# A change to a kernel

A Trainium2 kernel in raw Bass for eight cores. Each change is traced through the code before it is run; then its result is given, and at the end why.

## The inputs

From the reference program:

~~~python
kernel_name = 'mk_lm_tower_d2_tok_ids2048_r4_9e42ef'
~~~

The reference program's inputs, by name, type and shape, before any split over the cores:

~~~text
x: int32 [4, 512]
L0_tok_ts_w: float32 [129]
L0_tok_pos_w: float32 [1023]
L0_attn_wq_a: float32 [384, 512]
L0_attn_q_norm_w: float32 [384]
L0_attn_wq_b: float32 [3072, 384]
L0_attn_wkv_a: float32 [192, 512]
L0_attn_kv_norm_w: float32 [128]
L0_attn_wkv_b: float32 [4096, 128]
L0_attn_wo: float32 [512, 2048]
L0_ffn_w_gate_up: float32 [2816, 512]
L0_ffn_w_down: float32 [512, 1408]
L1_attn_wq: float32 [512, 512]
L1_attn_wk: float32 [512, 256]
L1_attn_wv: float32 [512, 256]
L1_attn_wo: float32 [512, 512]
L1_ffn_c_fc: float32 [512, 2048]
L1_ffn_c_proj: float32 [512, 2048]
~~~

## The kernel

This version passes the check below. Parts that the changes do not touch are left out, as marked.

~~~python
from contextlib import ExitStack
import numpy as np
import concourse.bass as bass
from concourse import mybir
F32 = mybir.dt.float32
F32R = mybir.dt.float32r
BF16 = mybir.dt.bfloat16
I32 = mybir.dt.int32
ALU = mybir.AluOpType
ACT = mybir.ActivationFunctionType
AX = mybir.AxisListType.X
P = 128
NCORES = 8
S = 512
D = 512
TT = S // P
NT = TT
KT = D // P
QT = TT // 2
NH = 16
LORA = 128
QLORA = 384
QK = QLORA // P
ROPE = 64
QKV0 = QLORA + LORA + ROPE
SCALE0 = float(LORA + ROPE) ** -0.5
# ... lines 27 to 30 left out
PAIRS, HALVES, HALF = NH // 2, NH, S // 2
# ... lines 32 to 40 left out
C_ROPEQ, C_ALL = C_N, C_N + 2 * S
def constants(half):
# ... lines 43 to 46 left out
    pos = np.arange(S, dtype=np.float32)
    inv = (1.0 / 10000.0 ** (np.arange(0, ROPE, 2, dtype=np.float32) / ROPE)).astype(np.float32)
    ang = (pos[:, None] * inv[None, :]).astype(np.float32)
    cos, sin = np.cos(ang), np.sin(ang)
    c[:, C_ROPEQ:C_ROPEQ + S] = np.concatenate([cos] * 4, 1).T
    c[:, C_ROPEQ + S:C_ALL] = np.concatenate([sin, -sin] * 2, 1).T
    k = np.concatenate([cos, cos, -sin, sin], 1).reshape(TT, P, 2 * ROPE)
    c[:, C_ROPEK:C_ROPEK + TT * 2 * ROPE] = k.transpose(1, 0, 2).reshape(P, -1)
# ... lines 55 to 57 left out
    t = np.concatenate([np.repeat(cos, 2, 1), np.stack([-sin, sin], -1).reshape(S, HD)], 1)
# ... lines 59 to 65 left out
def small_rows(ts_w, q_norm_w, kv_norm_w, following):
# ... lines 67 to 69 left out
    c[:, S_QN:S_QN + QK] = q_norm_w.reshape(QK, P).T
# ... lines 71 to 73 left out
    c[:, S_EXT:S_EXT + NT * 4] = np.concatenate([following.reshape(NT * 4, 32).T] * 4, 0).view(np.float32)
    return c
def tower_kernel(nc, a, out):
    ctx = ExitStack()
    with ctx:
        def sb(name, shape, dt=F32, c=ctx, side="left"):
            return c.enter_context(nc.sbuf_tensor(name, shape, dt, side=side))
# ... lines 81 to 88 left out
        PS = ctx.enter_context(nc.psum_tensor("PS", [P, 8, 512], F32))
        H = sb("H", [P, NT, D])
        CST = sb("CST", [P, C_N])
# ... lines 92 to 96 left out
        LNS = sb("LNS", [P, 9, NT])
# ... lines 98 to 102 left out
        TSC, QNW, KVW = SML[:, S_TS:S_TS + PASSES], SML[:, S_QN:S_QN + QK], SML[:, S_KV:S_KV + 1]
        EXT = SML[:, S_EXT:S_EXT + NT * 4].bitcast(I32)
        GRP, ID32 = SML[:, S_GRP:S_GRP + 1], SML[:, S_ID32:S_ID32 + 32]
        QNS = sb("QNS", [P, QK], F32)
# ... lines 107 to 112 left out
        def barrier(eng, clears=False):
# ... lines 114 to 123 left out
        wqk_scr = nc.dram_tensor("wqk_scr", [NH, P, QK, LORA], F32, kind="Internal").ap()
        TOK = sb("TOK", [P, NT, D])
# ... lines 126 to 128 left out
        WVO = sb("WVO", [P, NH - NT, D], c=arena_w)
        def head_out_weights(h):
            if TOK_HEAD <= h < TOK_HEAD + NT:
                return TOK[:, h - TOK_HEAD, :]
            return WVO[:, h if h < TOK_HEAD else h - NT, :]
# ... lines 134 to 137 left out
        WQKE = sb("WQKE", [P, 2, QK, LORA], F32, arena_l, "right")
        WA = sb("WA", [P, KT, QKV0], F32, arena_l, "right")
        QH, QLO, CH_, CLO, KH, KLO, VH, VLO, NOP = 0, 3, 6, 7, 8, 9, 10, 11, 12
        arena_h = ExitStack()
        OPS = sb("OPS", [P, NOP, S], F32R, arena_h)
        WQ = sb("WQ", [P, 2, QK, P], F32, arena_h)
        WH = sb("WH", [P, 2, QK, P], F32R, arena_h)
        WL = sb("WL", [P, 2, QK, P], F32R, arena_h)
        WR = sb("WR", [P, 2, QK, P], F32, arena_h)
        WRH = sb("WRH", [P, 2, QK, P], F32R, arena_h)
        WRL = sb("WRL", [P, 2, QK, P], F32R, arena_h)
        TRIG = sb("TRIG", [P, 2, S], F32, arena_h)
        PARTS = 2
        SPAN = 4 * S // PARTS
        with ExitStack() as ar:
            XB = sb("XB", [P, S], I32, ar)
            EXTF = sb("EXTF", [P, NT * 4], F32, ar)
            BITS = sb("BITS", [P, 2, 4 * S], I32, ar)
            EXB = sb("EXB", [P, 2, 4 * S], BF16, ar)
            MSK = sb("MSK", [P, PASSES, 4 * S], BF16, ar)
            POSW = sb("POSW", [P, S + D - P], F32, ar)
# ... lines 159 to 165 left out
            SSQ = sb("SSQ", [P, NT, 2], F32, ar)
            MSQ = sb("MSQ", [P, NT, 2], F32, ar)
            RMS = sb("RMS", [P, NT, 2], F32, ar)
            KR = sb("KR", [P, 2, 2, ROPE], F32, ar)
            QL = sb("QL", [P, 2, QLORA], F32, ar)
            CN = sb("CN", [P, 2, LORA], F32, ar)
            KP = sb("KP", [P, 2, 2 * ROPE], F32, ar)
# ... lines 173 to 176 left out
        mask_used = early_sem("mask_used"); h_ready = early_sem("h_ready")
# ... lines 178 to 189 left out
        trig_loaded = sem("trig_loaded"); rh_ready = sem("rh_ready"); rl_ready = sem("rl_ready"); qn_ps = sem("qn_ps")
        wh_ready = sem("wh_ready"); wl_ready = sem("wl_ready"); qp_ps = sem("qp_ps")
        QK_BANK, VO_BANK, RAW_BANK, ROPE_BANK, TURN_BANK0, XT_BANK0 = 2, 3, 4, 5, 6, 7
        HIS, LOS = QK + 3, QK + 2
        RAW_Q, RAW_C = PS[:, RAW_BANK, 0:QLORA], PS[:, RAW_BANK, QLORA:QLORA + LORA]
        RAW_K, KP_TURNED = PS[:, ROPE_BANK, 0:ROPE], PS[:, ROPE_BANK, P:2 * P]
# ... lines 196 to 215 left out
        def split_weights(eng, h):
# ... lines 217 to 220 left out
            eng.tensor_scalar(WH[:, u, :, :], WQ[:, u, :, :], 1.0, 1.0, ALU.mult, ALU.mult).then_inc(wh_ready, 1)
            eng.wait_ge(wh_ready, h + 1)
            eng.tensor_tensor(WL[:, u, :, :], WQ[:, u, :, :], WH[:, u, :, :].bitcast(F32), ALU.subtract)\
               .then_inc(wl_ready, 1)
        def split_rope_weights(eng, p):
            u = p % 2
            eng.wait_ge(wr_loaded[u], 16 * (p // 2 + 1))
            if p >= 2:
                eng.wait_ge(qp_ps, 2 * p - 2)
            eng.tensor_scalar(WRH[:, u, :, :], WR[:, u, :, :], 1.0, 1.0, ALU.mult, ALU.mult).then_inc(rh_ready, 1)
            eng.wait_ge(rh_ready, p + 1)
            eng.tensor_tensor(WRL[:, u, :, :], WR[:, u, :, :], WRH[:, u, :, :].bitcast(F32), ALU.subtract)\
               .then_inc(rl_ready, 1)
        def e_sync(eng):
# ... lines 235 to 237 left out
            eng.dma_start(POSW[:, :], bass.AP(a["pos_w"].tensor, 0, [[1, P], [1, S + D - P]])).then_inc(s_pos, 16)
            eng.dma_start(CST[:, :], a["consts"][:, 0:C_N]).then_inc(s_const, 16)
            w_load(eng, 3)
            eng.dma_start(WA[:, :, :], a["waT"].rearrange("(k p) n -> p k n", p=P)).then_inc(s_wa, 16)
            for h in range(NH):
                w_store(eng, h)
                if h + W0_AHEAD < NH:
                    w_load(eng, h + W0_AHEAD)
# ... lines 246 to 258 stand in the diff
            def value_low(n):
                eng.wait_ge(hi_ready, HIS * (n + 1))
                f = OPS[:, :, n * P:(n + 1) * P]
                eng.tensor_tensor(f[:, VLO, :], CN[:, n % 2, :], f[:, VH, :].bitcast(F32), ALU.subtract).then_inc(vlo_ready, 1)
            def rstd(n):
                eng.wait_ge(ln_var_ready, n + 1)
                eng.tensor_tensor(LNS[:, LRSTD, n:n + 1], LNS[:, LSQ, n:n + 1], NHALF[:, 0:1], ALU.pow).then_inc(ln_ready, 1)
            def rms(n):
                eng.wait_ge(ssq_ready, 2 * n + 2)
                eng.tensor_scalar(MSQ[:, n, :], SSQ[:, n, :], 1e-6, 1.0, ALU.add, ALU.mult).then_inc(msq_ready, 1)
                eng.wait_ge(msq_ready, n + 1)
                eng.tensor_tensor(RMS[:, n, :], MSQ[:, n, :], NHALF[:, 0:2], ALU.pow).then_inc(rms_ready, 1)
            rstd(0)
            rstd(1)
            rms(0)
            value_low(0)
            rstd(2)
# ... lines 276 to 283 stand in the diff
            for h in range(2):
                split_weights(eng, h)
            value_low(3)
        def e_act(eng):
            def exponent(n):
                if n >= 2:
                    eng.wait_ge(mask_ready, (n - 1) * PASSES)
# ... lines 291 to 293 left out
            def weights(*heads):
                for h in heads:
                    u = h % 2
                    eng.wait_ge(wqk_ps, h + 1)
                    if h >= 2:
                        eng.wait_ge(wqk_out[u], 16 * (h // 2))
                    eng.activation(flat(WQKE[:, u, :, :]), PS[:, QK_BANK, 0:QLORA], ACT.Copy).then_inc(wqk_sb, 1)
                    eng.wait_ge(wvo_ps, h + 1)
                    eng.activation(head_out_weights(h), PS[:, VO_BANK, :], ACT.Copy, scale=KVW).then_inc(wvo_sb, 1)
            def xnt(n):
# ... lines 304 to 306 left out
                eng.activation(flat(XNT[:, n % 2, :, :]), PS[:, XT_BANK0, :], ACT.Copy).then_inc(xt_ready, 1)
# ... lines 308 to 313 left out
            def latents(n):
# ... lines 315 to 318 left out
                eng.activation(CN[:, n % 2, :], RAW_C, ACT.Copy, scale=RMS[:, n, 0:1]).then_inc(latent_ready, 1)
                eng.activation(QL[:, n % 2, :], RAW_Q, ACT.Copy, scale=RMS[:, n, 1:2]).then_inc(latent_ready, 1)
            def high(n):
                f = OPS[:, :, n * P:(n + 1) * P]
                eng.wait_ge(kt_ps, n + 1)
                eng.activation(f[:, KH, :], KP_TURNED, ACT.Copy).then_inc(hi_ready, 1)
                for k in range(QK):
                    eng.activation(f[:, QH + k, :], PS[:, TURN_BANK0, k * P:(k + 1) * P], ACT.Copy, scale=QNS[:, k:k + 1])\
                       .then_inc(hi_ready, 1)
                eng.activation(f[:, CH_, :], C_TURNED, ACT.Copy, scale=KVW).then_inc(hi_ready, 1)
                eng.activation(f[:, VH, :], CN[:, n % 2, :], ACT.Copy).then_inc(hi_ready, 1)
            eng.dma_start(XB[:, :], a["x"].to_broadcast([P, S])).then_inc(s_ids, 16)
            exponent(0)
            weights(0)
            exponent(1)
            weights(1)
            weights(2)
            exponent(2)
            weights(3)
            weights(4)
# ... lines 339 to 342 left out
            weights(5)
# ... lines 344 to 346 left out
            weights(6)
            squares(1)
            latents(1)
            weights(7)
            high(1)
            xnt(2)
            weights(8, 9)
            squares(2)
            latents(2)
            xnt(3)
# ... lines 357 to 362 stand in the diff
            weights(14)
            high(3)
            weights(15)
        def e_dve(eng):
            def table_parts():
                k = 0
                for part in range(3):
# ... lines 370 to 375 left out
                    if part < 2:
                        eng.tensor_tensor(TSR[:, part, :], src, TSF[:, part, :], ALU.subtract).then_inc(s_tab, 1)
# ... lines 378 to 382 left out
            def expo(n):
                if n >= 2:
                    eng.wait_ge(exb_ready, PARTS * (n - 1))
                for r in range(4):
                    eng.tensor_scalar(BITS[:, n % 2, r * S:(r + 1) * S].bitcast(F32), XB[:, :], EXTF[:, 4 * n + r:4 * n + r + 1],
                                      None, ALU.subtract).then_inc(diff_ready, 1)
# ... lines 389 to 392 left out
            def masks(n, q0, q1):
                for q in range(q0, q1):
# ... lines 395 to 398 left out
                    eng.tensor_scalar(MSK[:, q, :], EXB[:, n % 2, :], GRP, float(BPP * q),
                                      ALU.subtract, ALU.is_equal).then_inc(mask_ready, 1)
            def add_pos(n):
# ... lines 402 to 404 left out
                eng.tensor_tensor(H[:, n, :], PS[:, n % 2, :], POSW[:, n * P:n * P + D], ALU.add).then_inc(h_ready, 1)
            def moments(n):
                eng.wait_ge(h_ready, n + 1)
# ... lines 408 to 411 left out
                eng.tensor_scalar(LNS[:, LSQ, n:n + 1], MV[:, n, 1:2], 1e-5, None, ALU.add).then_inc(ln_var_ready, 1)
            def norm(n):
# ... lines 414 to 416 left out
                eng.tensor_scalar(XN[:, n % 2, :], H[:, n, :], MV[:, n, 0:1], LNS[:, LRSTD, n:n + 1], ALU.subtract, ALU.mult)\
                   .then_inc(xn_ready, 1)
            def rope_key(n):
# ... lines 420 to 425 left out
                ropek = CST[:, C_ROPEK + n * 2 * ROPE:C_ROPEK + (n + 1) * 2 * ROPE]
                eng.tensor_tensor(KR[:, u, 0, :], RAW_K, ropek[:, 0:ROPE], ALU.mult).then_inc(kr_done, 1)
                eng.tensor_tensor(KR[:, u, 1, 0:32], RAW_K[:, 32:64], ropek[:, ROPE:ROPE + 32], ALU.mult).then_inc(kr_done, 1)
                eng.tensor_tensor(KR[:, u, 1, 32:64], RAW_K[:, 0:32], ropek[:, ROPE + 32:2 * ROPE], ALU.mult).then_inc(kr_done, 1)
                eng.wait_ge(kr_done, n * 3 + 3)
                for r in range(2):
                    eng.tensor_tensor(KP[:, u, r * ROPE:(r + 1) * ROPE], KR[:, u, 0, :], KR[:, u, 1, :],
                                      ALU.add).then_inc(kp_ready, 1)
            def low(n):
                f = OPS[:, :, n * P:(n + 1) * P]
                eng.wait_ge(hi_ready, HIS * n + 1)
                eng.tensor_tensor(f[:, KLO, :], KP_TURNED, f[:, KH, :].bitcast(F32), ALU.subtract).then_inc(lo_ready, 1)
                eng.wait_ge(hi_ready, HIS * n + QK + 2)
                for k in range(QK):
                    eng.scalar_tensor_tensor(f[:, QLO + k, :], PS[:, TURN_BANK0, k * P:(k + 1) * P], QNS[:, k:k + 1],
                                             f[:, QH + k, :].bitcast(F32), ALU.mult, ALU.subtract).then_inc(lo_ready, 1)
                eng.scalar_tensor_tensor(f[:, CLO, :], C_TURNED, KVW, f[:, CH_, :].bitcast(F32),
                                         ALU.mult, ALU.subtract).then_inc(lo_ready, 1)
# ... lines 444 to 476 left out
            moments(2)
            masks(3, 4, 6)
            norm(2)
            masks(3, 6, PASSES)
            rope_key(1)
            low(1)
            add_pos(3)
# ... lines 484 to 490 stand in the diff
            def weights(*heads):
                for h in heads:
                    u = h % W0_AHEAD
                    eng.wait_ge(w_loaded[u], 48 * (h // W0_AHEAD) + 48)
                    if h:
                        eng.wait_ge(wqk_sb, h)
                    for k in range(QK):
                        mm = eng.matmul(PS[:, QK_BANK, k * P:(k + 1) * P], WQN[:, u, k * P:(k + 1) * P], WKV[:, u, 0, :],
                                        start=True, stop=True)
                    mm.then_inc(wqk_ps, 1)
                    if h:
                        eng.wait_ge(wvo_sb, h)
                    eng.matmul(PS[:, VO_BANK, :], WKV[:, u, 1, :], WOT[:, u, :], start=True, stop=True).then_inc(wvo_ps, 1)
            def buckets(n, q0, q1):
                for q in range(q0, q1):
                    eng.wait_ge(mask_ready, n * PASSES + q + 1)
                    if q == 0 and n >= 2:
                        eng.wait_ge(h_ready, n - 1)
                    for part in range(3):
                        for r in range(4):
                            mm = eng.matmul(PS[32 * r:32 * r + 32, n % 2, :], TAB[:, part, q, :],
                                            MSK[:, q, r * S:(r + 1) * S],
# ... lines 513 to 536 left out
            def turn(n):
# ... lines 538 to 544 left out
                for k in range(QK):
                    mm = eng.transpose(PS[:, TURN_BANK0, k * P:(k + 1) * P], QL[:, u, k * P:(k + 1) * P], ident)
                mm.then_inc(kt_ps, 1)
            weights(0)
# ... lines 549 to 551 left out
            weights(1)
            buckets(0, 3, PASSES)
            weights(2)
            buckets(1, 0, 2)
            weights(3)
            buckets(1, 2, PASSES)
            xt(0)
            weights(4)
# ... lines 560 to 564 left out
            weights(5)
# ... lines 566 to 568 left out
            weights(6)
            for k in range(KT):
                buckets(3, k, k + 1)
                raw(1, k)
            weights(7)
            buckets(3, KT, PASSES)
            turn(1)
            xt(2)
# ... lines 577 to 583 stand in the diff
            weights(13, 14)
            turn(3)
            weights(15)
        arena_l.close()
        def pipeline(step, lag):
            for n in range(NT + lag):
                step(n, n % 2, lambda d: 0 <= n + d < NT)
# ... lines 591 to 611 left out
        def ring_load(eng, i):
# ... lines 613 to 616 left out
            elif i < NATURAL:
                t, c = divmod(i - T1, 2)
                src = a["w_down"].rearrange("(p t) k -> t p k", p=P)[t][:, c * CUT:(c + 1) * CUT]
            elif i < NATURAL + KT * 4:
                k, c = divmod(i - NATURAL, 4)
# ... lines 622 to 634 left out
        def sum_load(eng, i):
# ... lines 636 to 638 left out
            if i < SUMS // 2:
                k, c = divmod(i, FF // D)
# ... lines 641 to 684 left out
        def piece_rows(i):
            j = i - NATURAL
            if j < KT * 4:
                k, c = divmod(j, 4)
# ... lines 689 to 696 left out
        def weight_round(eng, i):
            eng.wait_ge(fw_mul, i - NATURAL + 1)
            eng.tensor_scalar(piece_rows(i)[1], FW[:, i % RING, 0:ring_cols(i)], MAGIC, MAGIC, ALU.add, ALU.subtract)\
# ... lines 700 to 702 left out
                return range(0)
            return range(NATURAL + MULS * (h - MULS_AT), NATURAL + MULS * (h + 1 - MULS_AT))
        def weight_dve(eng, h, j):
            if h < SCALE_AT:
                weight_peak(eng, PEAKS * h + j)
            elif h == SCALE_AT and j == 0:
                weight_scales(eng)
# ... lines 710 to 720 stand in the diff
            PR = sb("PR", [P, TT, S], F32, ar)
            PTH = sb("PTH", [P, TT, S], F32R, ar)
            PTL = sb("PTL", [P, TT, S], F32R, ar)
            OTH = sb("OTH", [P, 2, S], F32R, ar)
            OTL = sb("OTL", [P, 2, S], F32R, ar)
            VOH = sb("VOH", [P, 2, D], F32R, ar)
            VOL = sb("VOL", [P, 2, D], F32R, ar)
# ... lines 728 to 741 left out
        def piece_load(eng, i):
# ... lines 743 to 745 left out
            if i < PIECES // 2:
                k, c = divmod(i, 2)
# ... lines 748 to 753 left out
        def mean_dve(eng):
            eng.wait_ge(mean_ps, 1)
            sums = PS[:, 4, 0:SUMS].rearrange("p (w i) -> p w i", w=2)
            eng.tensor_reduce(WSUM[:, :], sums, AX, ALU.add).then_inc(mean_ready, 1)
# ... lines 758 to 761 left out
        def piece_round(eng, i):
# ... lines 763 to 766 left out
            eng.tensor_scalar(w, w, WSC[:, scale:scale + 1], MAGIC, ALU.mult, ALU.add).then_inc(piece_rounded, 1)
# ... lines 768 to 771 left out
        def piece_out(eng, i):
# ... lines 773 to 778 left out
            eng.activation(q, GW[:, i % GRING, :], ACT.Copy, bias=-MAGIC).then_inc(piece_used, 1)
        qn_hi = sem("qn_hi"); qp_prod = sem("qp_prod"); qp_sum = sem("qp_sum"); qp_hi = sem("qp_hi")
        qn_ready = sem("qn_ready"); qp_ready = sem("qp_ready")
# ... lines 782 to 786 left out
        SB, PTB, QB = 4, 6, 7
        HALF_AHEAD, ROTATIONS = 3, 5
        def tile_at(u, i):
            return (SB + 1 - u, 0) if i == 2 else (SB + u, P if i == 1 else 0)
        def rope_psum(j):
            return PS[:, 1 + j if j < HALF_AHEAD else QB, 0:HALF]
        def halves_by(h):
            return min(HALVES, HALF_AHEAD + h)
        def rope_stack(j, e):
            p, i = divmod(j, 2)
            return QPS[:, 2 * (p % 2) + e, i * HALF:(i + 1) * HALF]
        def rows_of(e):
            return slice(e * ROPE, (e + 1) * ROPE)
        def out_part(part):
# ... lines 801 to 806 stand in the diff
            eng.tensor_tensor(VOL[:, u, :], head_out_weights(h), VOH[:, u, :].bitcast(F32), ALU.subtract).then_inc(ready, 1)
        def a_sync(eng):
            for h in range(NH):
                if h == 2:
                    for u in range(2):
                        eng.wait_ge(wqk_out[u], 16 * (NH // 2))
                if h >= 2:
                    eng.wait_ge(wl_ready, h - 1)
                    head_weights(eng, h % 2, h)
                if h % 2 == 0 and h // 2 + 2 < PAIRS:
                    eng.wait_ge(rl_ready, h // 2 + 1)
# ... lines 818 to 820 left out
        def a_pool(eng):
# ... lines 822 to 825 left out
            for h in range(NH):
# ... lines 827 to 833 left out
                    split_weights(eng, h + 2)
                if h % 2 == 0 and h // 2 + 2 < PAIRS:
                    split_rope_weights(eng, h // 2 + 2)
            for n in range(2):
                rstd_pool(eng, n, MV, f_moments_ready, f_var_ready, f_rstd_ready)
                fx_norm_pool(eng, n)
        def a_dve(eng):
# ... lines 841 to 863 stand in the diff
                eng.tensor_reduce(NMX[:, u, i:i + 1], PS[:, bank, col:col + (i + 1) * P], AX, ALU.max, negate=True)\
                   .then_inc(max_ready, 1)
            def tile_recip(h, u, i):
                eng.wait_ge(p_ready, h * TT + i + 1)
                eng.reciprocal(RSUM[:, u, i:i + 1], SUM[:, u, i:i + 1]).then_inc(rs_ready, 1)
            def turned_low(h, u, i):
                eng.wait_ge(pt_hi, h * 3 + i)
                if i == 1:
                    eng.tensor_tensor(PTL[:, 0, 0:P], PS[:, PTB, 0:P], PTH[:, 0, 0:P].bitcast(F32), ALU.subtract)
                col = P if i == 1 else 0
                eng.tensor_tensor(PTL[:, 0:i + 1, i * P:(i + 1) * P],
                                  PS[:, PTB, col:col + (i + 1) * P].rearrange("p (k q) -> p k q", q=P),
                                  PTH[:, 0:i + 1, i * P:(i + 1) * P].bitcast(F32), ALU.subtract).then_inc(pt_ready, 1)
            def head_out(h, u, part=None):
# ... lines 878 to 894 stand in the diff
                tile_recip(h, u, 1)
                tile_recip(h, u, 2)
                if h:
                    head_out(h - 1, 1 - u)
                weight_dve(eng, h, 1)
# ... lines 900 to 922 stand in the diff
            for t in range(2):
                attention_residual(eng, t)
            head_out(NH - 1, 1, 1)
            for i in head_muls(NH - 1):
                weight_round(eng, i)
            fx_dve(eng, 0)
        def a_act(eng):
# ... lines 930 to 939 stand in the diff
                    eng.activation(PTH[:, 0, 0:P], PS[:, PTB, 0:P], ACT.Copy)
                col = P if i == 1 else 0
                eng.activation(PTH[:, 0:i + 1, i * P:(i + 1) * P],
                               PS[:, PTB, col:col + (i + 1) * P].rearrange("p (k q) -> p k q", q=P), ACT.Copy).then_inc(pt_hi, 1)
            def tile_exp(h, u, i):
                bank, col = tile_at(u, i)
                if i == 0 and h:
                    eng.wait_ge(pt_ps, h * 3)
                eng.wait_ge(max_ready, h * TT + max(i, 1) + 1)
                eng.activation(PR[:, i, 0:(i + 1) * P], PS[:, bank, col:col + (i + 1) * P], ACT.Exp,
                               bias=NMX[:, u, i:i + 1], accum_out=SUM[:, u, i:i + 1]).then_inc(p_ready, 1)
            def weights_high(h, u):
                eng.activation(VOH[:, u, :], head_out_weights(h), ACT.Copy).then_inc(vo_hi, 1)
            def out_high(h, u, part=None):
# ... lines 954 to 962 stand in the diff
                tile_exp(h, u, 1)
                tile_exp(h, u, 2)
# ... lines 965 to 976 stand in the diff
                    out_high(h, u, 0)
                for i in pieces[:1]:
# ... lines 979 to 1007 stand in the diff
                if i == 1:
                    eng.wait_ge(qn_ready, h + 1)
                    if h:
                        eng.wait_ge(p_ready, h * TT - 1)
                elif i == 2:
                    if h:
                        eng.wait_ge(p_ready, h * TT)
                else:
                    eng.wait_ge(p_ready, h * TT + 2)
                for r in ((0, 1) if i == 1 else (i,)):
                    w = (r + 1) * P
# ... lines 1019 to 1025 stand in the diff
                    mm = eng.matmul(o[:, t], IDB[:, :], MASKB[:, :], start=False, stop=True)
                mm.then_inc(s_ps, 1)
            def turn(h, u, i):
                eng.wait_ge(pn_ready, h * TT + i + 1)
                if 3 * h + i > 1:
                    eng.wait_ge(pt_ready, h * 3 + i - 1)
                if i == 1:
                    eng.transpose(PS[:, PTB, 0:P], PR[:, 0, 0:P], ident)
                col = P if i == 1 else 0
                for k in range(i + 1):
                    mm = eng.transpose(PS[:, PTB, col + k * P:col + (k + 1) * P], PR[:, i, k * P:(k + 1) * P], ident)
                mm.then_inc(pt_ps, 1)
            def values(h, part=None):
                tokens = out_part(part)
                eng.wait_ge(pt_ready, h * 3 + (1 if part == 0 else 3))
                eng.wait_ge(qp_prod, ROTATIONS * halves_by(h + 1))
# ... lines 1042 to 1048 stand in the diff
                eng.wait_ge(ot_ready, out_count(h, part))
# ... lines 1050 to 1064 stand in the diff
                if h:
                    values(h - 1)
                scores(h, u, 3)
                turn(h, u, 1)
                if more:
                    if h:
                        eng.wait_ge(ot_ready, h)
                    query_latent(h + 1, 1 - u)
                if h:
                    project(h - 1, 1 - u, (0, 1))
# ... lines 1075 to 1081 stand in the diff
                    values(h, 0)
                turn(h, u, 3)
                if more:
                    scores(h + 1, 1 - u, 1)
            project(NH - 1, 1, (0, 1), 0)
            values(NH - 1, 1)
            project(NH - 1, 1, (2, 3), 1)
# ... lines 1089 to 1091 left out
        KT1 = sb("KT1", [P, KVH, S], F32R)
# ... lines 1093 to 1095 left out
        KST = sb("KST", [P, NT, 6], F32)
        KMV = sb("KMV", [P, NT, 2], F32)
# ... lines 1098 to 1102 left out
        with ExitStack() as ar:
            FXT = sb("FXT", [P, NT, KT, P], BF16, ar)
# ... lines 1105 to 1131 left out
        def rstd_pool(eng, n, moments, s_moments, s_v, s_rstd, rows=(LSQ, LRSTD, LNM)):
            sq, rs, nm = (LNS[:, r, n:n + 1] for r in rows)
            eng.wait_ge(s_moments, 2 * n + 2)
            eng.tensor_scalar(sq, moments[:, n, 1:2], 1e-5, 1.0, ALU.add, ALU.mult).then_inc(s_v, 1)
# ... lines 1136 to 1142 left out
        def attention_residual(eng, t):
            eng.wait_ge(w_done, t + 1)
            eng.tensor_tensor(H[:, t, :], PS[:, t, :], H[:, t, :], ALU.add).then_inc(res_done, 1)
            eng.wait_ge(res_done, t + 1)
            moments_dve(eng, t, H, STAT, MV, f_moments_ready)
        def fx_norm_pool(eng, n):
            eng.wait_ge(f_rstd_ready, n + 1)
            eng.tensor_scalar(FXN[:, n, :], H[:, n, :], LNS[:, LNM, n:n + 1], LNS[:, LRSTD, n:n + 1], ALU.add, ALU.mult)\
               .then_inc(f_normed, 1)
        def fx_round_pool(eng, n):
            eng.wait_ge(f_step_ready, 2 * n + 2)
            eng.tensor_scalar(FXN[:, n, :], FXN[:, n, :], LNS[:, LRX, n:n + 1], MAGIC, ALU.mult, ALU.add).then_inc(f_rounded, 1)
        def fx_act(eng, n):
            eng.wait_ge(f_turned_ps, n + 1)
            eng.activation(flat(FXT[:, n, :, :]), PS[:, 0, :], ACT.Copy, bias=-MAGIC).then_inc(f_turned, 1)
# ... lines 1158 to 1188 left out
        def key_low_dve(eng, n):
            eng.wait_ge(k_high, n + 1)
            k = STKK[:, :, :, :].rearrange("p h (x y) d -> p h x y d", y=2)
            for x in range(2):
                eng.tensor_tensor(k[:, :, x, 1, :], KS[:, :].rearrange("p (h d) -> p h d", d=HD),
                                  k[:, :, x, 0, :].bitcast(F32), ALU.subtract).then_inc(k_low, 1)
        def own_tokens_dve(eng):
            own, other = CST[:, C_OWN:C_OWN + 1], CST[:, C_OWN + 1:C_OWN + 2]
            eng.wait_ge(k_turned, NT)
            eng.tensor_scalar(QXT[:, :, :, :], BXT[:, QT:, :, :], other, None, ALU.mult).then_inc(q_own_ready, 1)
            eng.wait_ge(q_own_ready, 1)
            eng.scalar_tensor_tensor(QXT[:, :, :, :], BXT[:, 0:QT, :, :], own, QXT[:, :, :, :], ALU.mult, ALU.add)\
               .then_inc(q_own_ready, 1)
        def key_sum_pool(eng, n):
# ... lines 1203 to 1205 left out
            eng.tensor_tensor(KS[:, :], KA[:, :], KB[:, :], ALU.add).then_inc(k_rotated, 1)
        def key_norm_pool(eng, n):
# ... lines 1208 to 1210 left out
            eng.tensor_scalar(BXN[:, n % 2, :], H[:, n, :], LNS[:, KNM, n:n + 1], LNS[:, KRSTD, n:n + 1],
                              ALU.add, ALU.mult).then_inc(k_normed, 1)
        def key_inputs_act(eng, n):
            eng.wait_ge(k_turned_ps, n + 1)
            eng.activation(flat(BXT[:, n, :, :]), PS[:, KEY_BANK[n], :], ACT.Copy).then_inc(k_turned, 1)
        def key_values_act(eng, n):
            eng.wait_ge(k_rotations, 3 * n + 3)
            eng.activation(VB[:, n, :, 0:HD], PS[:, KEY_BANK[n], KC:].rearrange("p (h d) -> p h d", d=HD), ACT.Copy).then_inc(k_values_ready, 1)
        def key_high_act(eng, n):
# ... lines 1220 to 1224 left out
            eng.activation(k[:, :, :, 0, :], src.unsqueeze(2).to_broadcast([P, KVH, 2, HD]), ACT.Copy).then_inc(k_high, 1)
        def key_turned_act(eng, n):
            for c in range(KVH // 4):
                eng.wait_ge(k_stack_ps, 2 * n + c + 1)
                eng.activation(KT1[:, 4 * c:4 * c + 4, n * P:(n + 1) * P],
                               PS[:, KTB[c], :].rearrange("p (g q) -> p g q", q=P), ACT.Copy).then_inc(k_stacked, 1)
        def key_inputs_pe(eng, n):
            eng.wait_ge(k_normed, n + 1)
            if n == 0:
                eng.wait_ge(f_turned, NT)
# ... lines 1235 to 1247 left out
        def key_turn_pe(eng, n):
            eng.wait_ge(k_low, 2 * n + 2)
            eng.wait_ge(f_hidden_turned, HTURNS * (NT if n else 2))
# ... lines 1251 to 1257 left out
        def query_products_pe(eng, t):
            eng.wait_ge(q_own_ready, 2)
            eng.wait_ge(f_up_scaled, NT * 3)
# ... lines 1261 to 1268 left out
        def f_dve(eng):
# ... lines 1270 to 1281 left out
            def hidden(n, u):
# ... lines 1283 to 1293 left out
                eng.tensor_scalar(HR[:, u, :], HM[:, u, :], FS[:, u, V_RH:V_RH + 1], MAGIC, ALU.mult, ALU.add)\
                   .then_inc(f_hidden_rounded, 1)
            def residual(n, u):
# ... lines 1297 to 1300 left out
                eng.tensor_tensor(H[:, n, :], H[:, n, :], FO[:, :], ALU.add).then_inc(f_out_added, 1)
# ... lines 1302 to 1307 left out
            def step(n, u, on):
                last = n == NT
# ... lines 1310 to 1332 left out
        def f_pool(eng):
# ... lines 1334 to 1348 left out
            def step(n, u, on):
# ... lines 1350 to 1353 left out
                for i in (n - 2, n - 1) if n == NT else (n - 2,) if on(-2) else ():
# ... lines 1355 to 1363 left out
        def f_act(eng):
# ... lines 1365 to 1371 left out
            def hidden_turned(n, u, *pieces):
                if n >= 2:
                    eng.wait_ge(f_down_ps, n - 1)
                for c in pieces:
                    k0, k1 = 4 * c, min(4 * c + 4, IT)
                    eng.wait_ge(f_hidden_ps, HTURNS * n + c + 1)
                    eng.activation(flat(HT[:, u, k0:k1, :]), PS[:, HT_BANK[c], 0:(k1 - k0) * P], ACT.Copy, bias=-MAGIC)\
# ... lines 1379 to 1382 left out
            def step(n, u, on):
                last = n == NT
# ... lines 1385 to 1408 left out
        def f_pe(eng):
# ... lines 1410 to 1443 left out
            def step(n, u, on):
                last = n == NT
# ... lines 1446 to 1476 left out
        with ExitStack() as ar:
# ... lines 1478 to 1482 left out
            PE1 = sb("PE1", [P, 3, 2, S], F32, ar)
            PT1 = sb("PT1", [P, 3, 2, S], F32, ar)
# ... lines 1485 to 1509 left out
        def b_dve(eng):
# ... lines 1511 to 1524 left out
            def query_sum(t):
                eng.wait_ge(b_rotations, 3 * t + 3)
                eng.tensor_tensor(RS[:, t, :], RA, RB, ALU.add).then_inc(b_rotated, 1)
            def low(t, g):
                eng.wait_ge(b_high, 2 * t + g + 1)
                h = slice(g * NH // 2, (g + 1) * NH // 2)
                r = RS[:, t, :].rearrange("p (h d) -> p h d", d=HD)[:, h, :]
                eng.tensor_tensor(STK[:, h, 2:4, :], r.unsqueeze(2).to_broadcast([P, NH // 2, 2, HD]),
                                  STK[:, h, 0:2, :].bitcast(F32), ALU.subtract).then_inc(b_low, 1)
            def own_rows():
                eng.wait_ge(own_rows_ready, 1)
                eng.scalar_tensor_tensor(HP, H[:, QT:, :], CST[:, C_OWN + 1:C_OWN + 2], HP, ALU.mult, ALU.add)\
# ... lines 1537 to 1558 left out
            def norm_out(m):
                hp, t = divmod(m, QT)
# ... lines 1561 to 1581 left out
        def b_act(eng):
            def high(t, g):
# ... lines 1584 to 1586 left out
                h = slice(g * NH // 2, (g + 1) * NH // 2)
                r = RS[:, t, :].rearrange("p (h d) -> p h d", d=HD)[:, h, :]
                eng.activation(STK[:, h, 0:2, :], r.unsqueeze(2).to_broadcast([P, NH // 2, 2, HD]), ACT.Copy).then_inc(b_high, 1)
            def stacks(t, g):
                for c in range(QCHUNKS // 2 * g, QCHUNKS // 2 * (g + 1)):
                    i = QCHUNKS * t + c
                    eng.wait_ge(b_stack_ps, i + 1)
                    eng.activation(QT1[:, 4 * c:4 * c + 4, t * P:(t + 1) * P],
                                   PS[:, 5 + i % 3, :].rearrange("p (g q) -> p g q", q=P), ACT.Copy).then_inc(b_stacked, 1)
            key_inputs_act(eng, 3)
            eng.activation(HP, H[:, 0:QT, :], ACT.Copy, scale=CST[:, C_OWN:C_OWN + 1]).then_inc(own_rows_ready, 1)
# ... lines 1598 to 1618 left out
            def turned(m):
# ... lines 1620 to 1622 left out
                eng.activation(PT1[:, m % 3, 1, :], PS[:, 5, :], ACT.Copy).then_inc(b_turned1, 1)
# ... lines 1624 to 1630 left out
            for t in range(QT):
                eng.wait_ge(b_out_ps, t + 1)
                eng.activation(flat(AOT[:, t % 2, :, :]), PS[:, 4 + t, :], ACT.Copy).then_inc(b_out_turned, 1)
# ... lines 1634 to 1638 left out
        def b_pe(eng):
# ... lines 1640 to 1657 left out
            eng.wait_ge(k_stacked, 2 * NT)
# ... lines 1659 to 1661 left out
            eng.wait_ge(k_stacked, 2 * NT)
            eng.wait_ge(k_rotations, 3 * NT)
            eng.wait_ge(k_values_ready, NT)
            eng.wait_ge(mean_ready, 1)
            eng.wait_ge(b_rotations, 3 * QT)
            def scores(m):
                hp, t = divmod(m, QT)
# ... lines 1669 to 1683 left out
            def values(m):
                hp, t = divmod(m, QT)
# ... lines 1686 to 1734 left out
        def g_dve(eng):
            def residual(t):
                eng.wait_ge(b_project_ps, t + 1)
                eng.tensor_tensor(prow(t), PS[:, OUT_BANK[t], :], prow(t), ALU.add).then_inc(b_residual_added, 1)
# ... lines 1739 to 1741 left out
            def norm(n):
                eng.wait_ge(g_rstd_ready, n + 1)
                eng.tensor_scalar(GXN[:, n, :], prow(n), GMV[:, n, 0:1], LNS[:, LRSTD, n:n + 1],
                                  ALU.subtract, ALU.mult).then_inc(g_normed, 1)
            def low(n):
                eng.wait_ge(g_high, n + 1)
                eng.tensor_tensor(GXL[:, n, :], PS[:, XT_BANK[n], :], GXH[:, n, :].bitcast(F32), ALU.subtract).then_inc(g_low, 1)
# ... lines 1749 to 1754 left out
            def rounded(n, c):
                eng.wait_ge(g_square_ready, CHUNKS * n + c + 1)
                q = slice(c * 512, (c + 1) * 512)
                eng.tensor_scalar(GQ[:, n, q], GR1[:, n, q], MAGIC, MAGIC, ALU.add, ALU.subtract).then_inc(g_steps_ready, 1)
# ... lines 1759 to 1762 left out
            def fin(n):
                eng.wait_ge(g_scale_parts, 4 * n + 4)
                eng.wait_ge(g_down_ps, n + 1)
                eng.scalar_tensor_tensor(prow(n), PS[:, PROJ_BANK[n], :], GV[:, n, G_ST:G_ST + 1], prow(n), ALU.mult, ALU.add)\
# ... lines 1767 to 1809 left out
        def g_act(eng):
            def high(n):
                eng.wait_ge(g_turned_ps, n + 1)
                eng.activation(GXH[:, n, :], PS[:, XT_BANK[n], :], ACT.Copy).then_inc(g_high, 1)
# ... lines 1814 to 1821 left out
            def turned(c):
                eng.wait_ge(g_steps_ps, c + 1)
                dst, src = turned_copy(0, c)
                eng.activation(dst, src, ACT.Copy).then_inc(g_steps_turned[0], 1)
# ... lines 1826 to 1960 left out
def layouts(inputs):
# ... lines 1962 to 1971 left out
    wpe = np.asarray(inputs["L0_attn_wq_b"]).reshape(NH, LORA + ROPE, QLORA)[:, LORA:]
    g["wpe"] = np.ascontiguousarray(wpe.reshape(NH // 2, 2 * ROPE, QLORA).transpose(0, 2, 1))
# ... lines 1974 to 1981 left out
    for core in range(NCORES):
        own = dict(g)
        seq = x[core // 2]
        own["consts"] = constants(core % 2)
# ... lines 1986 to 1989 left out
def kernel(**inputs):
# ... lines 1991 to 2002 left out
    return rows.reshape(NCORES // 2, S, D)
~~~

## The check

Each version is built for the chip and then run in the instruction-level simulator with its race detector on. The run must end, and the outputs must be finite and agree with the reference within bounds. A version can fail by a data race, a semaphore race, a deadlock, NaN or inf, wrong values, a read of memory that it has not written, or a refusal by the build. The simulator fills memory that was never written with NaN and refuses most reads of bytes that still belong to an earlier tile.

## Change 1, to the kernel above

~~~diff
--- before.py
+++ after.py
@@ -246,13 +246,12 @@
                 if h == 6:
                     for p in range(2):
                         rope_weights(eng, p)
+                    eng.dma_start(TRIG[:, :, :], a["consts"][:, C_ROPEQ:].rearrange("p (r n) -> p r n", r=2))\
+                       .then_inc(trig_loaded, 16)
                 if h == 8:
                     for u in range(2):
                         eng.wait_ge(wqk_out[u], 16)
                         head_weights(eng, u, u)
-                    eng.dma_start(TRIG[:, :, :], a["consts"][:, C_ROPEQ:].rearrange("p (r n) -> p r n", r=2))\
-                       .then_inc(trig_loaded, 16)
-            eng.wait_ge(trig_loaded, 16)
         def e_pool(eng):
             eng.memset(NHALF[:, :], -0.5).then_inc(s_pre, 1)
             eng.memset(ONES[:, :], 1.0).then_inc(s_pre, 1)
@@ -276,8 +275,8 @@
             rms(1)
             value_low(1)
             rstd(3)
+            split_rope_weights(eng, 0)
             rms(2)
-            split_rope_weights(eng, 0)
             value_low(2)
             split_rope_weights(eng, 1)
             rms(3)
@@ -357,6 +356,7 @@
             weights(10, 11)
             high(2)
             weights(12)
+            rope_high(eng, 0)
             squares(3)
             weights(13)
             latents(3)
@@ -484,7 +484,10 @@
             moments(3)
             norm(3)
             rope_key(2)
+            eng.wait_ge(trig_loaded, 16)
+            rope(eng, 0)
             low(2)
+            rope_low(eng, 0)
             rope_key(3)
             low(3)
         def e_pe(eng):
@@ -577,7 +580,10 @@
             weights(8, 9)
             raw(2, *range(KT))
             xt(3)
-            weights(10, 11)
+            weights(10)
+            eng.wait_ge(h_ready, NT)
+            query_rope(eng, 0)
+            weights(11)
             turn(2)
             weights(12)
             raw(3, *range(KT))
@@ -710,11 +716,11 @@
             elif h > MULS_AT and j < MULS:
                 weight_round(eng, head_muls(h - 1)[j])
         with ExitStack() as ar:
-            QNH = sb("QNH", [P, 2, S], F32R, ar)
-            QNL = sb("QNL", [P, 2, S], F32R, ar)
             QPC = sb("QPC", [P, HALF], F32, ar)
             QPF = sb("QPF", [P, HALF], F32, ar)
             QPS = sb("QPS", [P, 4, S], F32R, ar)
+            QNH = sb("QNH", [P, 2, S], F32R, ar)
+            QNL = sb("QNL", [P, 2, S], F32R, ar)
             NMX = sb("NMX", [P, 2, TT], F32, ar)
             SUM = sb("SUM", [P, 2, TT], F32, ar)
             RSUM = sb("RSUM", [P, 2, TT], F32, ar)
@@ -801,6 +807,39 @@
             return slice(0, S) if part is None else slice(part * HALF, (part + 1) * HALF)
         def out_count(h, part):
             return h + 1 + (part or 0)
+        def split_product(eng, out, lhs, rhs, start, stop, skip=False):
+            eng.matmul(out, lhs[0], rhs[0], start=start, stop=False, skip_group_check=skip)
+            eng.matmul(out, lhs[0], rhs[1], start=False, stop=False, skip_group_check=skip)
+            return eng.matmul(out, lhs[1], rhs[0], start=False, stop=stop, skip_group_check=skip)
+        def rope(eng, j):
+            q = slice((j % 2) * HALF, (j % 2 + 1) * HALF)
+            eng.wait_ge(qp_ps, j + 1)
+            if j:
+                eng.wait_ge(qp_ready, 2 * j)
+            eng.tensor_tensor(QPC[:, :], rope_psum(j), TRIG[:, 0, q], ALU.mult).then_inc(qp_prod, 1)
+            for r in range(0, P, ROPE // 2):
+                other = r ^ (ROPE // 2)
+                eng.tensor_tensor(QPF[other:other + ROPE // 2, :], rope_psum(j)[r:r + ROPE // 2, :],
+                                  TRIG[r:r + ROPE // 2, 1, q], ALU.mult).then_inc(qp_prod, 1)
+            eng.wait_ge(qp_prod, ROTATIONS * (j + 1))
+            eng.tensor_tensor(QPF[:, :], QPF[:, :], QPC[:, :], ALU.add).then_inc(qp_sum, 1)
+        def rope_low(eng, j):
+            eng.wait_ge(qp_hi, 2 * j + 2)
+            for e in range(2):
+                eng.tensor_tensor(rope_stack(j, e)[rows_of(1 - e), :], QPF[rows_of(e), :],
+                                  rope_stack(j, e)[rows_of(e), :].bitcast(F32), ALU.subtract).then_inc(qp_ready, 1)
+        def rope_high(eng, j):
+            eng.wait_ge(qp_sum, j + 1)
+            for e in range(2):
+                eng.activation(rope_stack(j, e)[rows_of(e), :], QPF[rows_of(e), :], ACT.Copy).then_inc(qp_hi, 1)
+        def query_rope(eng, j):
+            p, i = divmod(j, 2)
+            q = slice(i * HALF, (i + 1) * HALF)
+            eng.wait_ge(rl_ready, p + 1)
+            for k in range(QK):
+                mm = split_product(eng, rope_psum(j), (WRH[:, p % 2, k, :], WRL[:, p % 2, k, :]),
+                                   (OPS[:, QH + k, q], OPS[:, QLO + k, q]), k == 0, k == QK - 1)
+            mm.then_inc(qp_ps, 1)
         def weights_low(eng, h):
             u, (ready, count) = h % 2, vo_at(h)
             eng.wait_ge(vo_hi, h + 1)
@@ -841,23 +880,6 @@
             def query_low(h, u):
                 eng.wait_ge(qn_hi, h + 1)
                 eng.tensor_tensor(QNL[:, u, :], PS[:, QB, :], QNH[:, u, :].bitcast(F32), ALU.subtract).then_inc(qn_ready, 1)
-            def rope(j):
-                q = slice((j % 2) * HALF, (j % 2 + 1) * HALF)
-                eng.wait_ge(qp_ps, j + 1)
-                if j:
-                    eng.wait_ge(qp_ready, 2 * j)
-                eng.tensor_tensor(QPC[:, :], rope_psum(j), TRIG[:, 0, q], ALU.mult).then_inc(qp_prod, 1)
-                for r in range(0, P, ROPE // 2):
-                    other = r ^ (ROPE // 2)
-                    eng.tensor_tensor(QPF[other:other + ROPE // 2, :], rope_psum(j)[r:r + ROPE // 2, :],
-                                      TRIG[r:r + ROPE // 2, 1, q], ALU.mult).then_inc(qp_prod, 1)
-                eng.wait_ge(qp_prod, ROTATIONS * (j + 1))
-                eng.tensor_tensor(QPF[:, :], QPF[:, :], QPC[:, :], ALU.add).then_inc(qp_sum, 1)
-            def rope_low(j):
-                eng.wait_ge(qp_hi, 2 * j + 2)
-                for e in range(2):
-                    eng.tensor_tensor(rope_stack(j, e)[rows_of(1 - e), :], QPF[rows_of(e), :],
-                                      rope_stack(j, e)[rows_of(e), :].bitcast(F32), ALU.subtract).then_inc(qp_ready, 1)
             def tile_max(h, u, i):
                 bank, col = tile_at(u, i)
                 eng.wait_ge(s_ps, h * 3 + max(i, 1))
@@ -878,17 +900,13 @@
                 q = out_part(part)
                 eng.wait_ge(ot_hi, out_count(h, part))
                 eng.tensor_tensor(OTL[:, u, q], PS[:, QB, q], OTH[:, u, q].bitcast(F32), ALU.subtract).then_inc(ot_ready, 1)
-            rope(0)
-            rope_low(0)
             query_low(0, 0)
-            rope(1)
-            rope_low(1)
+            rope(eng, 1)
+            rope_low(eng, 1)
             tile_max(0, 0, 0)
             tile_max(0, 0, 1)
             for h in range(NH):
                 u, more = h % 2, h + 1 < NH
-                if h == 0:
-                    rope(2)
                 weight_dve(eng, h, 0)
                 tile_max(h, u, 2)
                 tile_recip(h, u, 0)
@@ -900,23 +918,25 @@
                 tile_max(h, u, 3)
                 tile_recip(h, u, 3)
                 weight_dve(eng, h, 2)
-                if h == 0:
-                    rope_low(2)
                 turned_low(h, u, 1)
                 if more:
                     query_low(h + 1, 1 - u)
+                if h == 0:
+                    rope(eng, HALF_AHEAD - 1)
                 if h >= VO_POOL:
                     weights_low(eng, h)
                 weight_dve(eng, h, 3)
+                if h == 0:
+                    rope_low(eng, HALF_AHEAD - 1)
                 turned_low(h, u, 2)
                 for j in range(halves_by(h), halves_by(h + 1)):
-                    rope(j)
+                    rope(eng, j)
                 weight_dve(eng, h, 4)
                 if not more:
                     head_out(h, u, 0)
                 turned_low(h, u, 3)
                 for j in range(halves_by(h), halves_by(h + 1)):
-                    rope_low(j)
+                    rope_low(eng, j)
                 if more:
                     tile_max(h + 1, 1 - u, 0)
                     tile_max(h + 1, 1 - u, 1)
@@ -930,10 +950,6 @@
             def query_high(h, u):
                 eng.wait_ge(qn_ps, h + 1)
                 eng.activation(QNH[:, u, :], PS[:, QB, :], ACT.Copy).then_inc(qn_hi, 1)
-            def rope_high(j):
-                eng.wait_ge(qp_sum, j + 1)
-                for e in range(2):
-                    eng.activation(rope_stack(j, e)[rows_of(e), :], QPF[rows_of(e), :], ACT.Copy).then_inc(qp_hi, 1)
             def turned_high(h, u, i):
                 eng.wait_ge(pt_ps, h * 3 + i)
                 if i == 1:
@@ -954,9 +970,8 @@
                 q = out_part(part)
                 eng.wait_ge(ot_ps, out_count(h, part))
                 eng.activation(OTH[:, u, q], PS[:, QB, q], ACT.Copy).then_inc(ot_hi, 1)
-            rope_high(0)
             query_high(0, 0)
-            rope_high(1)
+            rope_high(eng, 1)
             for h in range(NH):
                 u, more = h % 2, h + 1 < NH
                 tile_exp(h, u, 0)
@@ -965,12 +980,12 @@
                 if h:
                     out_high(h - 1, 1 - u)
                 tile_exp(h, u, TT - 1)
-                if h == 0:
-                    rope_high(2)
                 turned_high(h, u, 1)
                 if more:
                     query_high(h + 1, 1 - u)
                 weights_high(h, u)
+                if h == 0:
+                    rope_high(eng, HALF_AHEAD - 1)
                 pieces = head_sums(h)
                 turned_high(h, u, 2)
                 if not more:
@@ -979,29 +994,17 @@
                     sum_act(eng, i)
                 turned_high(h, u, 3)
                 for j in range(halves_by(h), halves_by(h + 1)):
-                    rope_high(j)
+                    rope_high(eng, j)
                 for i in pieces[1:]:
                     sum_act(eng, i)
             out_high(NH - 1, 1, 1)
         def a_pe(eng):
-            def split_product(out, lhs, rhs, start, stop, skip=False):
-                eng.matmul(out, lhs[0], rhs[0], start=start, stop=False, skip_group_check=skip)
-                eng.matmul(out, lhs[0], rhs[1], start=False, stop=False, skip_group_check=skip)
-                return eng.matmul(out, lhs[1], rhs[0], start=False, stop=stop, skip_group_check=skip)
             def query_latent(h, u):
                 eng.wait_ge(wl_ready, h + 1)
                 for k in range(QK):
-                    mm = split_product(PS[:, QB, :], (WH[:, u, k, :], WL[:, u, k, :]),
+                    mm = split_product(eng, PS[:, QB, :], (WH[:, u, k, :], WL[:, u, k, :]),
                                        (OPS[:, QH + k, :], OPS[:, QLO + k, :]), k == 0, k == QK - 1)
                 mm.then_inc(qn_ps, 1)
-            def query_rope(j):
-                p, i = divmod(j, 2)
-                q = slice(i * HALF, (i + 1) * HALF)
-                eng.wait_ge(rl_ready, p + 1)
-                for k in range(QK):
-                    mm = split_product(rope_psum(j), (WRH[:, p % 2, k, :], WRL[:, p % 2, k, :]),
-                                       (OPS[:, QH + k, q], OPS[:, QLO + k, q]), k == 0, k == QK - 1)
-                mm.then_inc(qp_ps, 1)
             def scores(h, u, i):
                 p, e = divmod(h, 2)
                 eng.wait_ge(qp_ready, 2 * (2 * p + (1 if i == 1 else 2)))
@@ -1019,7 +1022,7 @@
                     t = slice(r * P, w)
                     bank, col = tile_at(u, r)
                     o = PS[:, bank, col:col + w]
-                    split_product(o, (QNH[:, u, t], QNL[:, u, t]), (OPS[:, CH_, 0:w], OPS[:, CLO, 0:w]), True, False)
+                    split_product(eng, o, (QNH[:, u, t], QNL[:, u, t]), (OPS[:, CH_, 0:w], OPS[:, CLO, 0:w]), True, False)
                     stack = QPS[:, 2 * (p % 2) + e, t]
                     eng.matmul(o, stack, OPS[:, KH, 0:w], start=False, stop=False)
                     eng.matmul(o, stack, OPS[:, KLO, 0:w], start=False, stop=False)
@@ -1042,7 +1045,7 @@
                 tiles = range(tokens.stop // P)
                 for k in tiles:
                     q = slice(max(tokens.start, k * P), tokens.stop)
-                    mm = split_product(PS[:, QB, q], (OPS[:, VH, k * P:(k + 1) * P], OPS[:, VLO, k * P:(k + 1) * P]),
+                    mm = split_product(eng, PS[:, QB, q], (OPS[:, VH, k * P:(k + 1) * P], OPS[:, VLO, k * P:(k + 1) * P]),
                                        (PTH[:, k, q], PTL[:, k, q]), k == 0, k == tiles[-1])
                 mm.then_inc(ot_ps, 1)
             def project(h, u, tiles, part=None):
@@ -1050,15 +1053,14 @@
                 eng.wait_ge(*vo_at(h))
                 for t in tiles:
                     q = slice(t * P, (t + 1) * P)
-                    mm = split_product(PS[:, t, :], (OTH[:, u, q], OTL[:, u, q]), (VOH[:, u, :], VOL[:, u, :]),
+                    mm = split_product(eng, PS[:, t, :], (OTH[:, u, q], OTL[:, u, q]), (VOH[:, u, :], VOL[:, u, :]),
                                        h == 0, h == NH - 1, skip=True)
                     if h == NH - 1:
                         mm.then_inc(w_done, 1)
-            query_rope(0)
             query_latent(0, 0)
-            query_rope(1)
-            query_rope(2)
+            query_rope(eng, 1)
             scores(0, 0, 1)
+            query_rope(eng, 2)
             for h in range(NH):
                 u, more = h % 2, h + 1 < NH
                 scores(h, u, 2)
@@ -1075,7 +1077,7 @@
                 turn(h, u, 2)
                 for j in range(halves_by(h), halves_by(h + 1)):
                     eng.wait_ge(qn_ready, h + 2)
-                    query_rope(j)
+                    query_rope(eng, j)
                 if h:
                     project(h - 1, 1 - u, (2, 3))
                 if not more:
~~~

### Trace

1. The diff, hunk by hunk.
- e_sync: the `TRIG` load moves from h==8 to h==6. The closing `wait_ge(trig_loaded, 16)` on sync goes.
- e_pool: `split_rope_weights(eng, 0)` moves ahead of `rms(2)`.
- e_act: `rope_high(eng, 0)` is added after `weights(12)`.
- e_dve: a `trig_loaded` wait and `rope(eng, 0)` come before `low(2)`, and `rope_low(eng, 0)` after it.
- e_pe: `weights(10)`, a wait `h_ready >= NT`, `query_rope(eng, 0)`, `weights(11)`.
- Arena: QPC, QPF and QPS are now allocated before QNH and QNL.
- Five helpers move to tower level and take `eng`.
- a_dve, a_act, a_pe: the j=0 calls go. The j=2 calls move later; `query_rope(2)` goes after `scores(0,0,1)`.

2. Names. Does `e_dve` call helpers that do not exist yet? `a_dve` already calls `attention_residual`, and `a_pool` calls `rstd_pool`, both defined further down at tower level. The bodies therefore run after all definitions, and the E bodies see `rope`, `QPC` and `qp_sum`. Each moved body uses only tower names plus `eng`, and every printed call passes `eng`.

3. Inputs of `query_rope(0)`: WRH and WRL slot 0, and OPS rows QH..QH+2 and QLO..QLO+2, columns 0:256 (tiles 0 and 1). `rl_ready >= 1` covers both weight halves, since Pool waits on `rh_ready` before writing WRL. Who orders OPS, which the barrier used to cover? DVE runs `low(1)` and then `add_pos(3)`, whose increment takes `h_ready` to 4. `low(1)` waited for `hi_ready >= 6*1+3+2 = 11`; high(1) counts KH 7, QH 8,9,10, CH 11, so the QH rows are complete. The Trainium skill's VectorE page says the queue is strict FIFO and drains after each op, while warning that the drain is no data fence for an unsignalled reader. Here the reader waits on a semaphore from a later DVE instruction. The kernel makes the same use in `turned_low`, where the first subtract at i==1 carries no increment. Tile 0 precedes on the same engines. `h_ready >= 4` therefore carries OPS as well.

4. PSUM bank 1. `rope_psum(0)` is `PS[:, 1, 0:256]`. The last E user is buckets(3), since 3%2=1, read by `add_pos(3)`, which raises `h_ready` to 4. Other printed E banks are 0 (even `buckets`), 2 (QK), 3 (VO), 4 (RAW), 5 (ROPE), 6 (TURN), 7 (XT). DVE reads after `qp_ps >= 1`. The next printed writer of bank 1 is `project` in A, behind the `qp_prod` wait in `values`. No collision appears.

5. SBUF under the new early writes. E's arena starts XB 2048 B, EXTF 64 B, BITS 16384 B, so these end at 18496. QPC 1024 + QPF 1024 + QPS 8192 = 10240 B. With the arena base of E, QPC and QPF fall on XB, and QPS on EXTF and the front of BITS. Are these dead? XB and EXTF are read by `expo(3)` on DVE, before `add_pos(3)`, whose increment PE awaits before it raises the `qp_ps` that `rope(0)` waits for. BITS is read by ACT in `exponent(3)`, whose EXB is needed by `masks(3, ...)` on DVE, before `add_pos(3)`. ACT's own QPS writes wait for `qp_sum >= 1`, which DVE raises after those masks. If omitted allocations shift the base by some kilobytes, EXB and MSK follow, and both are finished by `add_pos(3)`. A base shift beyond those would reach live buffers; the allocations between the two arenas are left out, so only this range is shown safe. QNH and QNL are written only in A.

6. TRIG. It lies in arena_h, apart from E's scratch. DVE waits `trig_loaded >= 16` before its first read, and the printed readers are all in `rope` on DVE. The removed sync wait is replaced by one on the reader itself.

7. Deadlock in E. PE reaches `query_rope(0)` after xt(3), which needs norm(3), which DVE issues before `rope(0)`. `weights(10)` needs ACT weights(9), which is earlier on ACT. `rl_ready` needs Pool's split(0): behind rstd(3), hence DVE moments(3), also before `rope(0)`, and the WR load issued at h==6. Moving the split before rms(2) adds only that load, which needs no latents(2). DVE passes `rope(0)`, then low(2) needs high(2), ACT after weights(11), and PE turn(2). turn(2) needs rope_key(2), issued before `rope(0)`; its other waits are left out. ACT then does weights(12), waits `qp_sum >= 1` (met) and raises `qp_hi` to 2. DVE `rope_low(0)` passes, then rope_key(3), for which PE's raw(3) follows weights(12). No cycle closes.

8. Are QPC and QPF safe between steps? In `rope(0)` five products bring `qp_prod` to 5, then the sum waits 5 = ROTATIONS. `rope(1)` waits `qp_ready >= 2`, set by rope_low(0), itself after `qp_hi >= 2`. Both readers of QPF have finished.

9. Semaphores across the barrier. `qp_prod`, `qp_sum`, `qp_hi` and `qp_ready` now begin in E at 5, 1, 2, 2 and go on in A. They are made with `sem`, while most of the short-lived ones use `early_sem`. Could an early identifier be reused for them, or a barrier clear them? The bodies of both are left out. The printed distinction suggests that only early ones are cleared, so this stays a residual risk.

10. A phase start. PE: query_latent(0), query_rope(1) in bank 2, scores(0,0,1), query_rope(2) in bank 3. The scores wait `qp_ready >= 2`, met in E, and `qn_ready >= 1`, from query_low(0), now first on DVE. scores(0,0,2) waits for 4, from rope_low(1), ahead of the tile maxima. Tiles 0 and 1 use only query columns 0:256, which is half 0.

11. Half 2. DVE: turned_low(1), query_low(1), rope(2), rope_low(2), turned_low(2), rope(3). ACT: turned_high(1), query_high(1), weights_high, rope_high(2), turned_high(2). rope(2) needs `qp_ps >= 3`, issued before the loop. rope_high(2) needs `qp_sum >= 3`. weights_low, if run, needs vo_hi, raised before rope_high(2). PE turn(2) needs `pt_ready >= 1`, from turned_low(1). rope(3) then waits `qp_ready >= 6`, met. `values(0)` waits `qp_prod >= 5*4 = 20`, so bank 3 is read before project(0). scores(2,0,1) waits 6, far later. The last head is j = 15 through the unchanged loops.

12. Pool in A: `split_rope_weights(2)` waits `qp_ps >= 2`, meaning halves 0 and 1 are done with slot 0. That holds in the new order.

13. Forecast: no fault follows from the printed lines. The riskiest new access is PE's read of the OPS halves in E without its own `lo_ready` wait, closed by `eng.wait_ge(h_ready, NT)` standing behind `low(1)` on DVE. What remains is the unseen arena base and the identifiers of the semaphores.

Verdict before the run: it passes the check (chance of passing: 80 in 100).

### Result

The version passed the check.

## Why change 1 passed

A near version failed with a data race:

~~~text
RaceCondition: Single-core race (core 0)
READ(TRIG) without proper synchronization with prior op WRITE(TRIG) that updates trig_loaded to 16, but this READ only waited on trig_loaded >= 0. The prior op is SDMA packets on HWDGE queue of SP (qSPDynamicHW) engines 0,1,2,3,4,5,6,7,8,9,10,11,12,13,14,15 (#56 on engine 0).
Prior Instruction I-128 :  SP DMACopy out=[dt.float32@TRIG_set:[[1024, 128], [1, 1024]]] in=[dt.float32@in_consts_set+1282:[[2306, 128], [1, 1024]]] queue=qSPDynamicHW mode=Copy oob_is_err=True cce_op=AluOpType.bypass single_packet=False ant_dge_precooked=True  update:S[trig_loaded]+=16
[cut]
~~~

From that version to this one:

~~~diff
--- before.py
+++ after.py
@@ -247,11 +247,10 @@
                     for p in range(2):
                         rope_weights(eng, p)
+                    eng.dma_start(TRIG[:, :, :], a["consts"][:, C_ROPEQ:].rearrange("p (r n) -> p r n", r=2))\
+                       .then_inc(trig_loaded, 16)
                 if h == 8:
                     for u in range(2):
                         eng.wait_ge(wqk_out[u], 16)
                         head_weights(eng, u, u)
-                    eng.dma_start(TRIG[:, :, :], a["consts"][:, C_ROPEQ:].rearrange("p (r n) -> p r n", r=2))\
-                       .then_inc(trig_loaded, 16)
-            eng.wait_ge(trig_loaded, 16)
         def e_pool(eng):
             eng.memset(NHALF[:, :], -0.5).then_inc(s_pre, 1)
@@ -486,4 +485,5 @@
             norm(3)
             rope_key(2)
+            eng.wait_ge(trig_loaded, 16)
             rope(eng, 0)
             low(2)
~~~

The easiest place to break was the DVE read of `TRIG`. `rope(0)` used to run in phase A, while `e_sync` ended phase E with `eng.wait_ge(trig_loaded, 16)`, so the load had landed before any reader started. Once `rope(eng, 0)` runs inside `e_dve`, a wait on the sync engine no longer stands in front of it. The new line `eng.wait_ge(trig_loaded, 16)` directly before `rope(eng, 0)` does. All printed reads of `TRIG` are in `rope` on DVE, so it covers them all.

The near version kept the load under `if h == 8:` and the wait on sync, with none on DVE. Its message says the READ of `TRIG` "only waited on trig_loaded >= 0" after the SP write, I-128. The reading instruction is not printed; it is likely the `QPC` product in `rope(eng, 0)`. The message establishes the missing wait. The DMA page gives the matching rule: only the full count of 16 means that all data has landed.

The load's move to `h == 6` issues it earlier but orders no reader. A version with the DVE wait and the load at `h == 8` is not run. For the other early inputs, `eng.wait_ge(h_ready, NT)` stands behind `low(1)` and `add_pos(3)`, covering `OPS` and bank 1.

The trace in hindsight. The forecast was right. Step 6 decided it: the sync wait is replaced by one on the reader itself. Step 11 has one false phrase, "The last head is j = 15". There j counts halves, and half 15 is issued at h = 12, since `halves_by(12)` is 15 and `halves_by(13)` is 16. The waits of 6 and 20 recount correctly. Step 3 credits the strict FIFO queue to the VectorE page; that page gives the drain and its warning, while the strict FIFO order is stated on the PSUM and TensorE pages. Step 5 assumed the arena base, and step 9 guessed from the names `sem` and `early_sem`; the bodies are left out. The simulator pass settles both doubts for this build, and also the `OPS` read behind `h_ready` in step 3, as far as the detector sees. It settles nothing about the chip. Step 13 named the `OPS` read as riskiest, while the near run shows the `TRIG` read as a place that really breaks.

To carry over. When a reader is moved ahead of a phase barrier, check each DMA-loaded operand for a wait at the full count on the reader's own engine, or on an engine whose later semaphore increment the reader waits for; a wait that stays on the issuing engine at the end of the phase no longer covers it.
